# A change to a kernel

A Trainium2 kernel in raw Bass. Each change is traced through the code before it is run; then its result is given, and at the end why.

## The inputs

From the reference program:

~~~python
kernel_name = 'mk_seq_postln_d1_jaxref_r8_8a362b'
~~~

The reference program's inputs, by name, type and shape:

~~~text
L0_attn_x: float32 [16, 512, 128]
L0_attn_Wq: float32 [128, 128]
L0_attn_bq: float32 [128]
L0_attn_Wk: float32 [128, 128]
L0_attn_bk: float32 [128]
L0_attn_Wv: float32 [128, 128]
L0_attn_bv: float32 [128]
L0_attn_Wo: float32 [128, 128]
L0_attn_bo: float32 [128]
L0_attn_Wks: float32 [128]
L0_attn_bks: float32 []
L0_ffn_gate_w: float32 [8, 128]
L0_ffn_w1: float32 [8, 128, 128]
L0_ffn_w2: float32 [8, 128, 128]
L0_ffn_w3: float32 [8, 128, 128]
L0_ffn_w1s: float32 [1, 128, 128]
L0_ffn_w2s: float32 [1, 128, 128]
L0_ffn_w3s: float32 [1, 128, 128]
~~~

## The kernel

This version passes the check below. Parts that the changes do not touch are left out, as marked.

~~~python
from contextlib import ExitStack
import numpy as np
import concourse.bass as bass
from concourse import mybir
ALU = mybir.AluOpType
ACT = mybir.ActivationFunctionType
F32 = mybir.dt.float32
BF16 = mybir.dt.bfloat16
F32R = mybir.dt.float32r
AX_X = mybir.AxisListType.X
P = 128
B, T, C = 16, 512, 128
HEADS = 16
HS = C // HEADS
KEEP = 64
QB = 64
NBLK = T // QB
NCAND = NBLK - 1
EXPERTS = 8
NE = EXPERTS + 1
HIDDEN = 128
TILES = T // P
SCALE = 1.0 / HS ** 0.5
EPS = 1e-5
MASKED = -1e30
KVS = 2 * C + 1
PAIRS = HEADS // 2
GRP = 4
SHARED = EXPERTS
ORDER = [SHARED] + list(range(EXPERTS))
CONST_PARTS = [("ident", P), ("seen", P), ("future", P), ("future0", P), ("before", P),
# ... lines 32 to 48 left out
def post_ln_layer(nc, x, x_t, wq_t, bq, w_kvs, b_kvs, wo_t, bo, gate_t, w1, w3, w2, consts, out):
    gate_dram = nc.dram_tensor("gate_dram", (2, EXPERTS, T), F32, kind="Internal").ap()
    with ExitStack() as ctx:
        def sb(name, shape, dt=F32):
            return ctx.enter_context(nc.sbuf_tensor(name, shape, dt))
        def bank(name):
            return ctx.enter_context(nc.psum_tensor(name, [P, 512], F32))
        def sem(name):
            return ctx.enter_context(nc.semaphore(name))
        n_const = sum(w for _, w in CONST_PARTS)
        table = sb("table", [P, n_const])
        at, tables = 0, {}
# ... lines 61 to 100 left out
        z1 = sb("z1", [P, TILES, C])
        stats = sb("stats", [P, TILES, 6])
        mv = sb("mv", [P, TILES, 2])
# ... lines 104 to 109 left out
        x1t = sb("x1t", [P, 2, T])
        lmax = sb("lmax", [P, TILES])
        lsub = sb("lsub", [P, TILES, EXPERTS])
        lexp = sb("lexp", [P, TILES, EXPERTS])
        lsum = sb("lsum", [P, TILES])
        linv = sb("linv", [P, TILES])
        score = sb("score", [P, TILES, EXPERTS])
        better = sb("better", [P, TILES, EXPERTS, EXPERTS])
        equal = sb("equal", [P, TILES, EXPERTS, EXPERTS])
        rank8 = sb("rank8", [P, TILES, EXPERTS])
# ... lines 120 to 128 left out
        z2 = sb("z2", [P, TILES, C])
        w_in = gate_b[:].rearrange("p e t -> p (e t)")[:, 0:2 * NE * HIDDEN].rearrange(
            "p (w e h) -> p w e h", w=2, e=NE)
        stats2 = sb("stats2", [P, TILES, 6])
        mv2 = sb("mv2", [P, TILES, 2])
        rstd2 = sb("rstd2", [P, TILES])
        y_sb = sb("y_sb", [P, 2, TILES, C])
# ... lines 136 to 138 left out
        bank_o = bank("bank_o")
        bank_m = bank("bank_m")
        bank_g = bank("bank_g")
        bank_u = bank("bank_u")
# ... lines 143 to 163 left out
        y_done = sem("y_done")
        x1t_done = sem("x1t_done")
        logit_done = sem("logit_done")
        gatet_done = sem("gatet_done")
# ... lines 168 to 173 left out
        exp_done = sem("exp_done")
        x1t_ready = sem("x1t_ready")
        lexp_ready = sem("lexp_ready")
        gate_rows_ready = sem("gate_rows_ready")
# ... lines 178 to 187 left out
        attn_ready = sem("attn_ready")
        z1_ready = sem("z1_ready")
        stats_done = sem("stats_done")
        mv_ready = sem("mv_ready")
        x1_ready = sem("x1_ready")
        gate_step = sem("gate_step")
        lsub_ready = sem("lsub_ready")
        gate_ready = sem("gate_ready")
        gated_done = sem("gated_done")
        hid_ready = sem("hid_ready")
        z2_ready = sem("z2_ready")
        stats2_done = sem("stats2_done")
        mv2_ready = sem("mv2_ready")
        waited = sem("waited")
        y_ready = sem("y_ready")
# ... lines 203 to 209 left out
        N_WEIGHTS = 12
        N_MASKED = 2 * NBLK
        PART = NBLK // 2
        QBD_DMAS = 2 * HEADS
        def wait(eng, s, count):
            if not (isinstance(count, int) and count <= 0):
                eng.wait_ge(s, count)
        class Seq:
            def __init__(self, n, half, d=0):
                self.n, self.half = n + (half + d) // 2, (half + d) % 2
                self.b = 2 * self.n + self.half
        LOOP_FROM, LOOP_TO = 2, B - 2
        def steps(eng, step):
            def peeled(b):
                step(b // 2, b % 2, lambda d: 0 <= b + d < B)
            for b in range(LOOP_FROM):
                peeled(b)
            with eng.Fori(0, (LOOP_TO - LOOP_FROM) // 2) as i:
                for half in range(2):
                    step(i + LOOP_FROM // 2, half, lambda d: True)
            for b in range(LOOP_TO, B + 2):
                peeled(b)
        block = ctx.enter_context(nc.Block())
        @block.sync
        def _(sp):
            loads = [(table[:], consts), (wq_sb[:], wq_t), (bq_sb[:], bq), (wkvs_sb[:], w_kvs),
                     (bias_all[:], b_kvs.to_broadcast([P, KVS])),
                     (bias_new[KEEP:P, :], b_kvs.to_broadcast([P - KEEP, KVS])),
                     (wo_sb[:], wo_t), (bo_sb[:], bo.to_broadcast([P, C])), (gate_w[:], gate_t),
                     (w_in[:, 0], w1), (w_in[:, 1], w3), (w2_sb[:], w2)]
            def load_xt(s):
                sp.dma_start(xt_sb[:, s.half, :], x_t[s.b]).then_inc(xt_in[s.half], 16)
            def load_xn(s):
                sp.dma_start(xn_sb[:, s.half, :, :],
                             x[s.b].rearrange("(t p) c -> p t c", p=P)).then_inc(xn_in[s.half], 16)
            def hold(s, count):
                wait(sp, s, count)
                sp.sem_inc(waited, 1)
            def spread_queries(s, part):
                blocks = slice(part * PART, (part + 1) * PART)
                for src, dst in ((q_sb, qbd), (qb_sb, qbd_bf)):
                    for h in range(HEADS):
                        rows = slice(h * HS, (h + 1) * HS)
                        sp.dma_start(dst[rows, blocks, h, :],
                                     src[rows, s.half, :].rearrange("p (k q) -> p k q", q=QB)[:, blocks, :]
                                     ).then_inc(qbd_in[part], 16)
# ... lines 256 to 264 left out
            def step(n, half, has):
                now, nxt, prev, prev2 = Seq(n, half), Seq(n, half, 1), Seq(n, half, -1), Seq(n, half, -2)
                if has(0):
                    hold(b_done, N_MASKED * now.b)
                    spread_queries(now, 1)
                if has(1):
                    hold(kv_done, NCAND * now.b)
                    load_xt(nxt)
                    hold(z1_ready, TILES * now.b)
                    load_xn(nxt)
                    hold(q_ready, nxt.b + 1)
                    hold(b_done, N_MASKED * now.b + NBLK)
                    spread_queries(nxt, 0)
                if has(-2):
                    hold(y_ready, prev2.b + 1)
                    sp.dma_start(out[prev2.b].rearrange("(t p) c -> p t c", p=P),
                                 y_sb[:, prev2.half, :, :]).then_inc(y_out[prev2.half], 16)
            steps(sp, step)
            for half in range(2):
                sp.wait_ge(y_out[half], 16 * (B // 2) + 16)
        @block.gpsimd
        def _(pool):
# ... lines 287 to 293 left out
            def scale_x(s, n):
                if n == 1:
                    pool.wait_ge(gate_in, 16 * s.b + 16)
                    wait(pool, x_lo_ready, NE * s.b)
                else:
                    pool.wait_ge(x_lo_ready, NE * s.b + n)
                pool.tensor_tensor(xe[:], x1t[:, s.half, :], gate_b[:, ORDER[n], :], ALU.mult).then_inc(xe_ready, 1)
            def split_x(s, n):
                src = x1t[:, s.half, :] if n == 0 else xe[:]
                half_ = (s.half + n) % 2
                pool.wait_ge(x_hi_ready, NE * s.b + n + 1)
                pool.tensor_tensor(x_lo[:, half_, :], src, x_hi[:, half_, :], ALU.subtract).then_inc(x_lo_ready, 1)
            def gates_to_dram(s):
                pool.wait_ge(gate_rows_ready, s.b + 1)
                pool.sem_inc(waited, 1)
                pool.dma_start(gate_dram[s.half], gate_rows[:]).then_inc(gate_out, 16)
            def gates_to_all(s):
                pool.wait_ge(gate_out, 16 * s.b + 16)
                wait(pool, xe_ready, EXPERTS * s.b)
                pool.sem_inc(waited, 1)
                pool.dma_start(gate_b[:].rearrange("p e t -> p (e t)"),
                               gate_dram[s.half].rearrange("e t -> (e t)").partition_broadcast(P)
                               ).then_inc(gate_in, 16)
            def step(n, half, has):
                now, prev, prev2 = Seq(n, half), Seq(n, half, -1), Seq(n, half, -2)
                for k in range(NBLK):
                    if k < 5 and has(-2):
                        scale_x(prev2, k + 3)
                        split_x(prev2, k + 3)
                    if k == 0 and has(0):
                        pool.wait_ge(xn_in[now.half], 16 * now.n + 16)
                        pool.tensor_tensor(xn_sb[:, now.half], xn_sb[:, now.half],
                                           bo_sb[:].unsqueeze(1).to_broadcast([P, TILES, C]),
                                           ALU.add).then_inc(res_ready, 1)
                    if k == 2 and has(-1):
                        pool.wait_ge(mv_ready, prev.b + 1)
                        pool.tensor_tensor(var[:], mv[:, :, 1], eps[:], ALU.add).then_inc(var_done, 1)
                        pool.wait_ge(var_done, prev.b + 1)
                        pool.tensor_tensor(rstd[:], var[:], minus_half[:], ALU.pow).then_inc(rstd_ready, 1)
                    if k == 4 and has(-2):
                        scale_x(prev2, 8)
                        split_x(prev2, 8)
                    if k == 5 and has(-1):
                        gates_to_dram(prev)
                        split_x(prev, 0)
                        gates_to_all(prev)
                    if k == 6 and has(-1):
                        scale_x(prev, 1)
                        split_x(prev, 1)
                    if k == 6 and has(-2):
                        pool.wait_ge(mv2_ready, prev2.b + 1)
                        pool.tensor_tensor(var2[:], mv2[:, :, 1], eps[:], ALU.add).then_inc(var2_done, 1)
                        pool.wait_ge(var2_done, prev2.b + 1)
                        pool.tensor_tensor(rstd2[:], var2[:], minus_half[:], ALU.pow).then_inc(rstd2_ready, 1)
                    if k == 7 and has(-1):
                        scale_x(prev, 2)
                        split_x(prev, 2)
            steps(pool, step)
        @block.tensor
        def _(pe):
            def mm(out_, lhs, rhs, start=True, stop=True):
                return pe.matmul(out_, lhs, rhs, start=start, stop=stop, skip_group_check=True)
            m_reader = [None]
            def use_bank_m(reader, count_after):
                if m_reader[0]:
                    pe.wait_ge(*m_reader[0])
                m_reader[0] = (reader, count_after)
            def queries(s):
                pe.wait_ge(xt_in[s.half], 16 * s.n + 16)
                use_bank_m(q_ready, s.b + 1)
                mm(bank_m[:], wq_sb[:], xt_sb[:, s.half, :]).then_inc(q_done, 1)
            def project(s, c):
                wait(pe, mask_ready, NCAND * s.b + c - 1)
                if c == 1:
                    mm(bank_kv[:, 0:KVS], xt_sb[:, s.half, 0:P], wkvs_sb[:]).then_inc(kv_done, 1)
                    return
                mm(bank_kv[KEEP:P, 0:KVS], xt_sb[:, s.half, QB * c:QB * (c + 1)], wkvs_sb[:])
                pe.wait_ge(perm_ready, (NCAND - 1) * s.b + c - 1)
                mm(bank_kv[0:KEEP, 0:KVS], perm[:], kvs[:, c - 2, :]).then_inc(kv_done, 1)
            def turn(s, c):
                pe.wait_ge(kvs_ready, NCAND * s.b + c)
                pe.transpose(bank_kv[:, 3 * P:4 * P], kvs[:, c - 1, 2 * C:KVS].to_broadcast([P, P]), ident)
                use_bank_m(kt_ready, NCAND * s.b + c)
                pe.transpose(bank_m[:, 0:P], kvs[:, c - 1, 0:C], ident).then_inc(tp_done, 1)
            def count(s, c):
                pe.wait_ge(beats_ready, NCAND * s.b + c)
                mm(bank_kv[:, 3 * P:4 * P], seen_bf[:], beats[:], stop=False)
                mm(bank_kv[:, 3 * P:4 * P], ident_bf[:], future_bf[:], start=False).then_inc(count_done, 1)
            def logits_a(s, k, g):
                c = max(k, 1) - 1
                if k % PART == 0 and g == 0:
                    pe.wait_ge(qbd_in[k // PART], QBD_DMAS * 16 * (s.b + 1))
                if k == 0 and g == 0:
                    pe.wait_ge(kt_ready, NCAND * s.b + 1)
                if k > 0 and g == 0:
                    pe.wait_ge(mask_ready, NCAND * s.b + k)
                    pe.wait_ge(kt_ready, NCAND * s.b + k)
                wait(pe, max_ready, N_MASKED * s.b + 2 * k + g)
                mm(bank_a[:], ident_bf[:], mask[:, k, :].unsqueeze(1).to_broadcast([P, 4, P]), stop=False)
                for p in range(4):
                    last = mm(bank_a[:, p * P:(p + 1) * P],
                              qbd_bf[:, k, 8 * g + 2 * p:8 * g + 2 * p + 2, :].rearrange("p h q -> p (h q)"),
                              kt_bf[:, c, :], start=False, stop=p == 3)
                last.then_inc(a_done, 1)
            def logits_b(s, k, g):
                c = max(k, 1) - 1
                wait(pe, exp_done, N_MASKED * s.b + 2 * k + g)
                mm(bank_b[:], kt[:, c, :], qbd[:, k, 8 * g:8 * g + 8, :].rearrange("p h q -> p (h q)"),
                   stop=False)
                mm(bank_b[:], mask[:, k, :], ident_bf[:].unsqueeze(1).to_broadcast([P, 4, P]),
                   start=False, stop=False)
                pe.wait_ge(max_ready, N_MASKED * s.b + 2 * k + g + 1)
                for p in range(4):
                    last = mm(bank_b[:, p * P:(p + 1) * P],
                              rowmax[:, k % 2, 4 * g + p:4 * g + p + 1].to_broadcast([P, P]),
                              negid_bf[:], start=False, stop=p == 3)
                last.then_inc(b_done, 1)
            def values(s, k):
                c = max(k, 1) - 1
                wait(pe, attn_ready, NBLK * s.b + k)
                pe.wait_ge(vals_ready, NCAND * s.b + c + 1)
                pe.wait_ge(exp_done, N_MASKED * s.b + 2 * k + 2)
                if k == 0:
                    pe.wait_ge(weighted, s.b + 1)
                for col in range(2):
                    for pair in range(2):
                        for g in range(GRP):
                            rows = slice(32 * g, 32 * g + 32)
                            lhs = ones_pair[:, pair, :] if col else vals[:, c, pair, rows]
                            h = 4 * g + 2 * pair
                            last = mm(bank_o[rows, P * col:P * (col + 1)], lhs,
                                      probs[:, k % 2, h:h + 2, :].rearrange("p h q -> p (h q)"),
                                      start=col == 0 and pair == 0, stop=pair == 1)
                last.then_inc(o_done, 1)
            def project_out(s, j):
                pe.wait_ge(attn_ready, NBLK * s.b + 2 * j + 2)
                use_bank_m(z1_ready, TILES * s.b + j + 1)
                for h in range(2):
                    last = mm(bank_m[:, 0:C], attn[:, h].rearrange("p k q -> p (k q)"), wo2[:, h, :],
                              start=h == 0, stop=h == 1)
                last.then_inc(y_done, 1)
            def turn_x1(s):
                pe.wait_ge(x1_ready, s.b + 1)
                use_bank_m(x1t_ready, s.b + 1)
                for t in range(TILES):
                    last = pe.transpose(bank_m[:, t * P:(t + 1) * P], x1[:, s.half, t, :], ident)
                last.then_inc(x1t_done, 1)
            def gate_logits(s):
                pe.wait_ge(x1t_ready, s.b + 1)
                use_bank_m(lsub_ready, s.b + 1)
                for t in range(TILES):
                    last = mm(bank_m[:, EXPERTS * t:EXPERTS * (t + 1)], x1t[:, s.half, t * P:(t + 1) * P], gate_w[:])
                last.then_inc(logit_done, 1)
            def turn_gates(s):
                pe.wait_ge(gate_ready, s.b + 1)
                use_bank_m(gate_rows_ready, s.b + 1)
                for t in range(TILES):
                    last = pe.transpose(bank_m[0:EXPERTS, t * P:(t + 1) * P], gate[:, t, :], ident)
                last.then_inc(gatet_done, 1)
            def up(s, n):
                e = ORDER[n]
                wait(pe, hid_ready, NE * s.b + n)
                pe.wait_ge(x_lo_ready, NE * s.b + n + 1)
                if isinstance(s.b, int) and s.b == 0 and n == 0:
                    pe.wait_ge(w_lo_ready, 1)
                hi, lo = x_hi[:, (s.half + n) % 2, :], x_lo[:, (s.half + n) % 2, :]
                for w, (bank_, done) in enumerate(((bank_g, g_done), (bank_u, u_done))):
                    mm(bank_[:], w_hi[:, w, e, :], hi, stop=False)
                    mm(bank_[:], w_hi[:, w, e, :], lo, start=False, stop=False)
                    mm(bank_[:], w_lo[:, w, e, :], hi, start=False).then_inc(done, 1)
            def down(s, n):
                e = ORDER[n]
                pe.wait_ge(hid_ready, NE * s.b + n + 1)
                if n == 0:
                    wait(pe, z2_ready, s.b)
                for t in range(TILES):
                    last = mm(bank_f[:, t * C:(t + 1) * C], hid[:, (s.half + n) % 2, t * P:(t + 1) * P], w2_sb[:, e, :],
                              start=n == 0 and t == 0, stop=n == NE - 1)
                if n == NE - 1:
                    last.then_inc(ffn_done, 1)
            pe.wait_ge(weights_in, 16 * N_WEIGHTS)
            pe.wait_ge(tables_ready, 1)
            queries(Seq(0, 0))
            project(Seq(0, 0), 1)
            turn(Seq(0, 0), 1)
            def step(n, half, has):
                now, nxt, prev, prev2 = Seq(n, half), Seq(n, half, 1), Seq(n, half, -1), Seq(n, half, -2)
                if has(0):
                    m_reader[0] = (kt_ready, NCAND * now.b + 1)
                for k in range(NBLK):
                    if has(0):
                        logits_a(now, k, 0)
                    if k < 6 and has(-2):
                        up(prev2, k + 2)
                    if k >= 6 and has(-1):
                        up(prev, k - 6)
                    if has(0):
                        logits_a(now, k, 1)
                    if k == 4 and has(-1):
                        gate_logits(prev)
                    if k == 5 and has(-1):
                        turn_gates(prev)
                    if has(0) and k > 0:
                        logits_b(now, k - 1, 0)
                    if has(-1) and k == 0:
                        logits_b(prev, NBLK - 1, 0)
                    if has(0) and k < NCAND:
                        count(now, k + 1)
                    if k < 6 and has(-2):
                        down(prev2, k + 1)
                    if k == 6 and has(-2):
                        down(prev2, 8)
                    if k == 7 and has(-1):
                        down(prev, 0)
                    if has(0) and k > 0:
                        logits_b(now, k - 1, 1)
                    if has(-1) and k == 0:
                        logits_b(prev, NBLK - 1, 1)
                    if has(0) and k + 2 <= NCAND:
                        project(now, k + 2)
                    if has(1) and k == NBLK - 1:
                        project(nxt, 1)
                    if k in (4, 6) and has(0):
                        project_out(now, k // 2 - 2)
                    if k in (0, 2) and has(-1):
                        project_out(prev, k // 2 + 2)
                    if k == 5 and has(-2):
                        up(prev2, 8)
                        down(prev2, 7)
                    if k >= 2 and has(0):
                        values(now, k - 2)
                    if k < 2 and has(-1):
                        values(prev, NBLK - 2 + k)
                    if has(0) and k + 2 <= NCAND:
                        turn(now, k + 2)
                    if has(1) and k == NBLK - 1:
                        turn(nxt, 1)
                    if k == 3 and has(-1):
                        turn_x1(prev)
                    if k == 4 and has(1):
                        queries(nxt)
            steps(pe, step)
        @block.scalar
        def _(act):
            act.wait_ge(weights_in, 16 * N_WEIGHTS)
            def queries(s):
                act.wait_ge(q_done, s.b + 1)
                act.activation(q_sb[:, s.half, :], bank_m[:], ACT.Identity, bias=bq_sb[:])
                act.activation(qb_sb[:, s.half, :], bank_m[:], ACT.Identity, bias=bq_sb[:]).then_inc(q_ready, 1)
            def pair_values(s, c):
                act.wait_ge(kvs_ready, NCAND * s.b + c)
                for pair in range(2):
                    last = act.activation(
                        vals[:, c - 1, pair].rearrange("p (g r i) -> p g r i", g=GRP, r=2)[:, :, pair, :],
                        kvs[:, c - 1, C:2 * C].rearrange("p (g r i) -> p g r i", g=GRP, r=2)[:, :, pair, :], ACT.Copy)
                last.then_inc(vals_ready, 1)
            def keys(s, c):
                act.wait_ge(tp_done, NCAND * s.b + c)
                act.activation(kt_bf[:, c - 1, :], bank_m[:, 0:P], ACT.Copy)
                act.activation(kt[:, c - 1, :], bank_m[:, 0:P], ACT.Copy).then_inc(kt_ready, 1)
            def exps(s, k, g):
                act.wait_ge(b_done, N_MASKED * s.b + 2 * k + g + 1)
                act.activation(probs[:, k % 2, 8 * g:8 * g + 8, :].rearrange("p h q -> p (h q)"),
                               bank_b[:], ACT.Exp, scale=SCALE).then_inc(exp_done, 1)
            def tanh(s, n):
                act.wait_ge(g_done, NE * s.b + n + 1)
                act.activation(tanh_g[:], bank_g[:], ACT.Tanh, scale=0.5).then_inc(tanh_done, 1)
            def upper_x(s, n):
                wait(act, u_done, NE * s.b + n - 1)
                if n > 0:
                    act.wait_ge(xe_ready, EXPERTS * s.b + n)
                else:
                    act.wait_ge(x1t_ready, s.b + 1)
                src = x1t[:, s.half, :] if n == 0 else xe[:]
                act.activation(x_hi[:, (s.half + n) % 2, :], src, ACT.Copy).then_inc(x_hi_ready, 1)
            act.activation(w_hi[:], w_in, ACT.Copy).then_inc(w_hi_ready, 1)
            queries(Seq(0, 0))
            pair_values(Seq(0, 0), 1)
            keys(Seq(0, 0), 1)
            def step(n, half, has):
                now, nxt, prev, prev2 = Seq(n, half), Seq(n, half, 1), Seq(n, half, -1), Seq(n, half, -2)
                for k in range(NBLK):
                    if k < 6 and has(-2):
                        tanh(prev2, k + 2)
                    if k >= 6 and has(-1):
                        tanh(prev, k - 6)
                    if k < 5 and has(-2):
                        upper_x(prev2, k + 3)
                    if k == 4 and has(-1):
                        act.wait_ge(lsub_ready, prev.b + 1)
                        act.activation(lexp[:], lsub[:], ACT.Exp).then_inc(lexp_ready, 1)
                    for g in range(2):
                        if has(0) and k > 0:
                            exps(now, k - 1, g)
                        if has(-1) and k == 0:
                            exps(prev, NBLK - 1, g)
                        if k == 5 and g == 0 and has(-1):
                            act.wait_ge(gatet_done, prev.b + 1)
                            act.activation(gate_rows[:], bank_m[0:EXPERTS, :], ACT.Copy).then_inc(gate_rows_ready, 1)
                    if has(0) and k + 2 <= NCAND:
                        pair_values(now, k + 2)
                        keys(now, k + 2)
                    if has(1) and k == NBLK - 1:
                        pair_values(nxt, 1)
                        keys(nxt, 1)
                    if k == 3 and has(-1):
                        act.wait_ge(x1t_done, prev.b + 1)
                        act.activation(x1t[:, prev.half, :], bank_m[:], ACT.Copy).then_inc(x1t_ready, 1)
                    if k == 4 and has(1):
                        queries(nxt)
                    if k == 4 and has(-2):
                        upper_x(prev2, 8)
                    if k == 5 and has(-2):
                        tanh(prev2, 8)
                    if k == 5 and has(-1):
                        upper_x(prev, 0)
                    if k >= 6 and has(-1):
                        upper_x(prev, k - 5)
            steps(act, step)
        @block.vector
        def _(dve):
            dve.memset(qbd_bf[:], 0.0).then_inc(zeroed, 1)
            dve.memset(vals[:], 0.0)
            dve.memset(ones_pair[:], 0.0).then_inc(ones_zeroed, 1)
            dve.memset(bias_new[0:KEEP, :], 0.0)
            dve.wait_ge(ones_zeroed, 1)
            for pair in range(2):
                dve.memset(ones_pair[:, pair, 16 * pair:16 * pair + 16], 1.0)
            dve.wait_ge(weights_in, 16 * N_WEIGHTS)
            dve.tensor_copy(ident_bf[:], ident)
            dve.tensor_scalar(negid_bf[:], ident, -1.0, None, ALU.mult)
            dve.tensor_copy(seen_bf[:], tables["seen"])
            dve.tensor_copy(future_bf[:], tables["future"])
            dve.tensor_scalar(mask[:, 0, :], tables["future0"], MASKED, None, ALU.mult)
            for h in range(2):
                last = dve.tensor_scalar(wo2[:, h, :], wo_sb[:], tables["odd"][:, h:h + 1], None, ALU.mult)
            last.then_inc(tables_ready, 1)
            def candidates(s, c):
                dve.wait_ge(kv_done, NCAND * s.b + c)
                bias = bias_all if c == 1 else bias_new
                dve.tensor_tensor(kvs[:, c - 1, :], bank_kv[:, 0:KVS], bias[:], ALU.add).then_inc(kvs_ready, 1)
            def ranks(s, c):
                dve.wait_ge(tp_done, NCAND * s.b + c)
                own = kvs[:, c - 1, 2 * C:KVS]
                dve.scalar_tensor_tensor(ties[:], bank_kv[:, 3 * P:4 * P], own, tables["before"],
                                         ALU.is_equal, ALU.mult).then_inc(ties_done, 1)
                dve.wait_ge(ties_done, NCAND * s.b + c)
                dve.scalar_tensor_tensor(beats[:], bank_kv[:, 3 * P:4 * P], own, ties[:],
                                         ALU.is_lt, ALU.add, accum_out=wins[:]).then_inc(beats_ready, 1)
                if c < NCAND:
                    dve.wait_ge(beats_ready, NCAND * s.b + c)
                    dve.tensor_scalar(perm[:], tables["slot"], wins[:], None, ALU.is_equal).then_inc(perm_ready, 1)
            def masks(s, c):
                dve.wait_ge(count_done, NCAND * s.b + c)
                dve.tensor_scalar(mask[:, c, :], bank_kv[:, 3 * P:4 * P], KEEP - 0.5, MASKED,
                                  ALU.is_ge, ALU.mult).then_inc(mask_ready, 1)
            def maxima(s, k, g):
                dve.wait_ge(a_done, N_MASKED * s.b + 2 * k + g + 1)
                dve.tensor_reduce(rowmax[:, k % 2, 4 * g:4 * g + 4],
                                  bank_a[:].rearrange("p (a j) -> p a j", a=4), AX_X, ALU.max).then_inc(max_ready, 1)
            def weigh(s):
                dve.wait_ge(exp_done, N_MASKED * s.b + 2)
                e = probs[0:QB, 0, :, :]
                dve.tensor_tensor(e, e, tables["times"][0:QB, :].unsqueeze(1).to_broadcast([QB, HEADS, QB]),
                                  ALU.mult).then_inc(weighted, 1)
            def normalise(s, k):
                dve.wait_ge(o_done, NBLK * s.b + k + 1)
                dve.reciprocal(rden[:].rearrange("p h q -> p (h q)"), bank_o[:, P:2 * P]).then_inc(rden_done, 1)
                dve.wait_ge(rden_done, NBLK * s.b + k + 1)
                dve.tensor_tensor(attn[:, :, k % 2, :], bank_o[:, 0:P].rearrange("p (h q) -> p h q", h=2),
                                  rden[:], ALU.mult).then_inc(attn_ready, 1)
            def residual(s, j):
                dve.wait_ge(y_done, TILES * s.b + j + 1)
                if j == 0:
                    dve.wait_ge(res_ready, s.b + 1)
                dve.tensor_tensor(z1[:, j, :], bank_m[:, 0:C], xn_sb[:, s.half, j, :], ALU.add).then_inc(z1_ready, 1)
            def layernorm_stats(s, z, z_sem, z_count, st, st_sem, mv_, mv_sem):
                dve.wait_ge(z_sem, z_count)
                for t in range(TILES):
                    dve.bn_stats(st[:, t, :], z[:, t, :]).then_inc(st_sem, 1)
                dve.wait_ge(st_sem, TILES * s.b + TILES)
                dve.sem_inc(waited, 1)
                for t in range(TILES):
                    last = dve.bn_aggr(mv_[:, t, :], st[:, t, :])
                last.then_inc(mv_sem, 1)
            def layernorm_apply(s, z, mv_, rstd_, rstd_sem, dst, dst_sem):
                dve.wait_ge(rstd_sem, s.b + 1)
                for t in range(TILES):
                    last = dve.tensor_scalar(dst[:, s.half, t, :], z[:, t, :], mv_[:, t, 0:1], rstd_[:, t:t + 1],
                                             ALU.subtract, ALU.mult)
                last.then_inc(dst_sem, 1)
            over_e = [P, TILES, EXPERTS]
            over_ee = [P, TILES, EXPERTS, EXPERTS]
            def gates_shift(s):
                logits = bank_m[:, 0:TILES * EXPERTS].rearrange("p (t e) -> p t e", e=EXPERTS)
                dve.wait_ge(logit_done, s.b + 1)
                dve.tensor_reduce(lmax[:], logits, AX_X, ALU.max).then_inc(gate_step, 1)
                dve.wait_ge(gate_step, 9 * s.b + 1)
                dve.tensor_tensor(lsub[:], logits, lmax[:].unsqueeze(2).to_broadcast(over_e),
                                  ALU.subtract).then_inc(lsub_ready, 1)
            def gates(s):
                at = [1]
                def step_of(ins):
                    at[0] += 1
                    ins.then_inc(gate_step, 1)
                    dve.wait_ge(gate_step, 9 * s.b + at[0])
                dve.wait_ge(lexp_ready, s.b + 1)
                step_of(dve.tensor_reduce(lsum[:], lexp[:], AX_X, ALU.add))
                step_of(dve.reciprocal(linv[:], lsum[:]))
                step_of(dve.tensor_tensor(score[:], lexp[:], linv[:].unsqueeze(2).to_broadcast(over_e), ALU.mult))
                other = score[:].unsqueeze(2).to_broadcast(over_ee)
                own = score[:].unsqueeze(3).to_broadcast(over_ee)
                step_of(dve.tensor_tensor(equal[:], other, own, ALU.is_equal))
                step_of(dve.tensor_tensor(equal[:].rearrange("p t e f -> p t (e f)"),
                                          equal[:].rearrange("p t e f -> p t (e f)"),
                                          tables["lower8"].unsqueeze(1).to_broadcast([P, TILES, EXPERTS ** 2]),
                                          ALU.mult))
                step_of(dve.tensor_tensor(better[:], other, own, ALU.is_gt))
                step_of(dve.tensor_tensor(better[:], better[:], equal[:], ALU.add))
                step_of(dve.tensor_reduce(rank8[:], better[:], AX_X, ALU.add))
                dve.scalar_tensor_tensor(gate[:], rank8[:], 1.5, score[:], ALU.is_lt, ALU.mult).then_inc(gate_ready, 1)
            def hidden(s, n):
                dve.wait_ge(tanh_done, NE * s.b + n + 1)
                dve.scalar_tensor_tensor(gated[:], tanh_g[:], 1.0, bank_g[:],
                                         ALU.add, ALU.mult).then_inc(gated_done, 1)
                dve.wait_ge(u_done, NE * s.b + n + 1)
                dve.wait_ge(gated_done, NE * s.b + n + 1)
                dve.scalar_tensor_tensor(hid[:, (s.half + n) % 2, :], gated[:], 0.5, bank_u[:],
                                         ALU.mult, ALU.mult).then_inc(hid_ready, 1)
            candidates(Seq(0, 0), 1)
            ranks(Seq(0, 0), 1)
            def step(n, half, has):
                now, nxt, prev, prev2 = Seq(n, half), Seq(n, half, 1), Seq(n, half, -1), Seq(n, half, -2)
                for k in range(NBLK):
                    if has(0):
                        maxima(now, k, 0)
                    if has(0):
                        maxima(now, k, 1)
                    if k == 4 and has(-1):
                        gates_shift(prev)
                    if k < 6 and has(-2):
                        hidden(prev2, k + 2)
                    if has(0) and k < NCAND:
                        masks(now, k + 1)
                    if k >= 6 and has(-1):
                        hidden(prev, k - 6)
                    if k == 3 and has(-1):
                        layernorm_apply(prev, z1, mv, rstd, rstd_ready, x1, x1_ready)
                    if k == 7 and has(-2):
                        dve.wait_ge(y_out[prev2.half], 16 * prev2.n + 16)
                        dve.sem_inc(waited, 1)
                        layernorm_apply(prev2, z2, mv2, rstd2, rstd2_ready, y_sb, y_ready)
                    if k == 1 and has(0):
                        weigh(now)
                    if has(0) and k + 2 <= NCAND:
                        candidates(now, k + 2)
                    if has(1) and k == NBLK - 1:
                        candidates(nxt, 1)
                    if k in (4, 6) and has(0):
                        residual(now, k // 2 - 2)
                    if k in (0, 2) and has(-1):
                        residual(prev, k // 2 + 2)
                    if k == 5 and has(-2):
                        hidden(prev2, 8)
                    if k >= 2 and has(0):
                        normalise(now, k - 2)
                    if k < 2 and has(-1):
                        normalise(prev, NBLK - 2 + k)
                    if has(0) and k + 2 <= NCAND:
                        ranks(now, k + 2)
                    if has(1) and k == NBLK - 1:
                        ranks(nxt, 1)
                    if k == 4 and has(-1):
                        gates(prev)
                    if k == 2 and has(-1):
                        layernorm_stats(prev, z1, z1_ready, TILES * prev.b + TILES, stats, stats_done, mv, mv_ready)
                    if k == 6 and has(-2):
                        dve.wait_ge(ffn_done, prev2.b + 1)
                        dve.tensor_tensor(z2[:], bank_f[:].rearrange("p (t c) -> p t c", c=C), x1[:, prev2.half],
                                          ALU.add).then_inc(z2_ready, 1)
                        layernorm_stats(prev2, z2, z2_ready, prev2.b + 1, stats2, stats2_done, mv2, mv2_ready)
            steps(dve, step)
def kernel(**inputs):
    import concourse.bacc as bacc
    from concourse.bass_utils import run_bass_kernel_spmd
    a = {k.replace("L0_", ""): np.asarray(v) for k, v in inputs.items()}
    experts = {n: np.concatenate([a[f"ffn_{n}"], a[f"ffn_{n}s"]]) for n in ("w1", "w3", "w2")}
    arrays = {
        "x": a["attn_x"],
        "x_t": a["attn_x"].transpose(0, 2, 1),
        "wq_t": a["attn_Wq"].T,
        "bq": a["attn_bq"][:, None],
        "w_kvs": np.concatenate([a["attn_Wk"].T, a["attn_Wv"].T, a["attn_Wks"][:, None]], axis=1),
        "b_kvs": np.concatenate([a["attn_bk"], a["attn_bv"], a["attn_bks"].reshape(1)])[None, :],
        "wo_t": a["attn_Wo"].T,
        "bo": a["attn_bo"][None, :],
        "gate_t": a["ffn_gate_w"].T,
        "w1": experts["w1"].transpose(1, 0, 2),
        "w3": experts["w3"].transpose(1, 0, 2),
        "w2": experts["w2"].transpose(1, 0, 2),
        "consts": shape_constants(),
    }
    nc = bacc.Bacc("TRN2", target_bir_lowering=False, num_devices=1)
    arrays = {f"in_{n}": np.ascontiguousarray(v) for n, v in arrays.items()}
    args = [nc.dram_tensor(n, v.shape, mybir.dt.from_np(v.dtype), kind="ExternalInput").ap() for n, v in arrays.items()]
    args.append(nc.dram_tensor("out_y", (B, T, C), F32, kind="ExternalOutput").ap())
    post_ln_layer(nc, *args)
    r = run_bass_kernel_spmd(nc, [arrays], core_ids=[0])
    return r.results[0]["out_y"]
~~~

## The check

Each version is built for the chip and then run in the instruction-level simulator with its race detector on. The run must end, and the outputs must be finite and agree with the reference within bounds. A version can fail by a data race, a semaphore race, a deadlock, NaN or inf, wrong values, a read of memory that it has not written, or a refusal by the build. The simulator fills memory that was never written with NaN and refuses most reads of bytes that still belong to an earlier tile.

## Change 1, to the kernel above

~~~diff
--- before.py
+++ after.py
@@ -340,7 +340,7 @@
                     if k == 6 and has(-1):
                         scale_x(prev, 1)
                         split_x(prev, 1)
-                    if k == 6 and has(-2):
+                    if k == 7 and has(-2):
                         pool.wait_ge(mv2_ready, prev2.b + 1)
                         pool.tensor_tensor(var2[:], mv2[:, :, 1], eps[:], ALU.add).then_inc(var2_done, 1)
                         pool.wait_ge(var2_done, prev2.b + 1)
@@ -483,14 +483,18 @@
                 for k in range(NBLK):
                     if has(0):
                         logits_a(now, k, 0)
+                    if k == 4 and has(-1):
+                        gate_logits(prev)
                     if k < 6 and has(-2):
                         up(prev2, k + 2)
                     if k >= 6 and has(-1):
                         up(prev, k - 6)
+                    if k in (4, 6) and has(0):
+                        project_out(now, k // 2 - 2)
+                    if k in (0, 2) and has(-1):
+                        project_out(prev, k // 2 + 2)
                     if has(0):
                         logits_a(now, k, 1)
-                    if k == 4 and has(-1):
-                        gate_logits(prev)
                     if k == 5 and has(-1):
                         turn_gates(prev)
                     if has(0) and k > 0:
@@ -501,35 +505,31 @@
                         count(now, k + 1)
                     if k < 6 and has(-2):
                         down(prev2, k + 1)
+                    if k == 5 and has(-2):
+                        up(prev2, 8)
+                        down(prev2, 7)
                     if k == 6 and has(-2):
                         down(prev2, 8)
                     if k == 7 and has(-1):
                         down(prev, 0)
+                    if k >= 2 and has(0):
+                        values(now, k - 2)
+                    if k < 2 and has(-1):
+                        values(prev, NBLK - 2 + k)
+                    if k == 3 and has(-1):
+                        turn_x1(prev)
+                    if has(0) and k + 2 <= NCAND:
+                        project(now, k + 2)
+                    if has(1) and k == NBLK - 1:
+                        project(nxt, 1)
                     if has(0) and k > 0:
                         logits_b(now, k - 1, 1)
                     if has(-1) and k == 0:
                         logits_b(prev, NBLK - 1, 1)
                     if has(0) and k + 2 <= NCAND:
-                        project(now, k + 2)
-                    if has(1) and k == NBLK - 1:
-                        project(nxt, 1)
-                    if k in (4, 6) and has(0):
-                        project_out(now, k // 2 - 2)
-                    if k in (0, 2) and has(-1):
-                        project_out(prev, k // 2 + 2)
-                    if k == 5 and has(-2):
-                        up(prev2, 8)
-                        down(prev2, 7)
-                    if k >= 2 and has(0):
-                        values(now, k - 2)
-                    if k < 2 and has(-1):
-                        values(prev, NBLK - 2 + k)
-                    if has(0) and k + 2 <= NCAND:
                         turn(now, k + 2)
                     if has(1) and k == NBLK - 1:
                         turn(nxt, 1)
-                    if k == 3 and has(-1):
-                        turn_x1(prev)
                     if k == 4 and has(1):
                         queries(nxt)
             steps(pe, step)
@@ -590,21 +590,21 @@
                         if k == 5 and g == 0 and has(-1):
                             act.wait_ge(gatet_done, prev.b + 1)
                             act.activation(gate_rows[:], bank_m[0:EXPERTS, :], ACT.Copy).then_inc(gate_rows_ready, 1)
+                        if k == 5 and g == 0 and has(-2):
+                            tanh(prev2, 8)
+                        if k == 3 and g == 0 and has(-1):
+                            act.wait_ge(x1t_done, prev.b + 1)
+                            act.activation(x1t[:, prev.half, :], bank_m[:], ACT.Copy).then_inc(x1t_ready, 1)
                     if has(0) and k + 2 <= NCAND:
                         pair_values(now, k + 2)
                         keys(now, k + 2)
                     if has(1) and k == NBLK - 1:
                         pair_values(nxt, 1)
                         keys(nxt, 1)
-                    if k == 3 and has(-1):
-                        act.wait_ge(x1t_done, prev.b + 1)
-                        act.activation(x1t[:, prev.half, :], bank_m[:], ACT.Copy).then_inc(x1t_ready, 1)
                     if k == 4 and has(1):
                         queries(nxt)
                     if k == 4 and has(-2):
                         upper_x(prev2, 8)
-                    if k == 5 and has(-2):
-                        tanh(prev2, 8)
                     if k == 5 and has(-1):
                         upper_x(prev, 0)
                     if k >= 6 and has(-1):
@@ -691,26 +691,27 @@
                 dve.wait_ge(gate_step, 9 * s.b + 1)
                 dve.tensor_tensor(lsub[:], logits, lmax[:].unsqueeze(2).to_broadcast(over_e),
                                   ALU.subtract).then_inc(lsub_ready, 1)
-            def gates(s):
-                at = [1]
-                def step_of(ins):
-                    at[0] += 1
-                    ins.then_inc(gate_step, 1)
-                    dve.wait_ge(gate_step, 9 * s.b + at[0])
+            def gate_chain(s, ins, at):
+                ins.then_inc(gate_step, 1)
+                dve.wait_ge(gate_step, 9 * s.b + at)
+            def pairs_of(s):
+                return (score[:].unsqueeze(2).to_broadcast(over_ee), score[:].unsqueeze(3).to_broadcast(over_ee))
+            def gates_softmax(s):
                 dve.wait_ge(lexp_ready, s.b + 1)
-                step_of(dve.tensor_reduce(lsum[:], lexp[:], AX_X, ALU.add))
-                step_of(dve.reciprocal(linv[:], lsum[:]))
-                step_of(dve.tensor_tensor(score[:], lexp[:], linv[:].unsqueeze(2).to_broadcast(over_e), ALU.mult))
-                other = score[:].unsqueeze(2).to_broadcast(over_ee)
-                own = score[:].unsqueeze(3).to_broadcast(over_ee)
-                step_of(dve.tensor_tensor(equal[:], other, own, ALU.is_equal))
-                step_of(dve.tensor_tensor(equal[:].rearrange("p t e f -> p t (e f)"),
-                                          equal[:].rearrange("p t e f -> p t (e f)"),
-                                          tables["lower8"].unsqueeze(1).to_broadcast([P, TILES, EXPERTS ** 2]),
-                                          ALU.mult))
-                step_of(dve.tensor_tensor(better[:], other, own, ALU.is_gt))
-                step_of(dve.tensor_tensor(better[:], better[:], equal[:], ALU.add))
-                step_of(dve.tensor_reduce(rank8[:], better[:], AX_X, ALU.add))
+                gate_chain(s, dve.tensor_reduce(lsum[:], lexp[:], AX_X, ALU.add), 2)
+                gate_chain(s, dve.reciprocal(linv[:], lsum[:]), 3)
+                gate_chain(s, dve.tensor_tensor(score[:], lexp[:], linv[:].unsqueeze(2).to_broadcast(over_e),
+                                                ALU.mult), 4)
+                other, own = pairs_of(s)
+                gate_chain(s, dve.tensor_tensor(equal[:], other, own, ALU.is_equal), 5)
+                ee = equal[:].rearrange("p t e f -> p t (e f)")
+                gate_chain(s, dve.tensor_tensor(ee, ee, tables["lower8"].unsqueeze(1).to_broadcast(
+                    [P, TILES, EXPERTS ** 2]), ALU.mult), 6)
+            def gates_choose(s):
+                other, own = pairs_of(s)
+                gate_chain(s, dve.tensor_tensor(better[:], other, own, ALU.is_gt), 7)
+                gate_chain(s, dve.tensor_tensor(better[:], better[:], equal[:], ALU.add), 8)
+                gate_chain(s, dve.tensor_reduce(rank8[:], better[:], AX_X, ALU.add), 9)
                 dve.scalar_tensor_tensor(gate[:], rank8[:], 1.5, score[:], ALU.is_lt, ALU.mult).then_inc(gate_ready, 1)
             def hidden(s, n):
                 dve.wait_ge(tanh_done, NE * s.b + n + 1)
@@ -727,32 +728,34 @@
                 for k in range(NBLK):
                     if has(0):
                         maxima(now, k, 0)
+                    if k == 4 and has(-1):
+                        gates_shift(prev)
+                    if k == 5 and has(-1):
+                        gates_choose(prev)
+                    if k == 7 and has(-2):
+                        layernorm_stats(prev2, z2, z2_ready, prev2.b + 1, stats2, stats2_done, mv2, mv2_ready)
+                    if k in (4, 6) and has(0):
+                        residual(now, k // 2 - 2)
+                    if k in (0, 2) and has(-1):
+                        residual(prev, k // 2 + 2)
                     if has(0):
                         maxima(now, k, 1)
-                    if k == 4 and has(-1):
-                        gates_shift(prev)
                     if k < 6 and has(-2):
                         hidden(prev2, k + 2)
-                    if has(0) and k < NCAND:
-                        masks(now, k + 1)
                     if k >= 6 and has(-1):
                         hidden(prev, k - 6)
+                    if k == 2 and has(-1):
+                        layernorm_stats(prev, z1, z1_ready, TILES * prev.b + TILES, stats, stats_done, mv, mv_ready)
                     if k == 3 and has(-1):
                         layernorm_apply(prev, z1, mv, rstd, rstd_ready, x1, x1_ready)
+                    if k == 4 and has(-1):
+                        gates_softmax(prev)
                     if k == 7 and has(-2):
                         dve.wait_ge(y_out[prev2.half], 16 * prev2.n + 16)
                         dve.sem_inc(waited, 1)
                         layernorm_apply(prev2, z2, mv2, rstd2, rstd2_ready, y_sb, y_ready)
-                    if k == 1 and has(0):
-                        weigh(now)
-                    if has(0) and k + 2 <= NCAND:
-                        candidates(now, k + 2)
-                    if has(1) and k == NBLK - 1:
-                        candidates(nxt, 1)
-                    if k in (4, 6) and has(0):
-                        residual(now, k // 2 - 2)
-                    if k in (0, 2) and has(-1):
-                        residual(prev, k // 2 + 2)
+                    if has(0) and k < NCAND:
+                        masks(now, k + 1)
                     if k == 5 and has(-2):
                         hidden(prev2, 8)
                     if k >= 2 and has(0):
@@ -760,18 +763,19 @@
                     if k < 2 and has(-1):
                         normalise(prev, NBLK - 2 + k)
                     if has(0) and k + 2 <= NCAND:
+                        candidates(now, k + 2)
+                    if has(1) and k == NBLK - 1:
+                        candidates(nxt, 1)
+                    if k == 1 and has(0):
+                        weigh(now)
+                    if has(0) and k + 2 <= NCAND:
                         ranks(now, k + 2)
                     if has(1) and k == NBLK - 1:
                         ranks(nxt, 1)
-                    if k == 4 and has(-1):
-                        gates(prev)
-                    if k == 2 and has(-1):
-                        layernorm_stats(prev, z1, z1_ready, TILES * prev.b + TILES, stats, stats_done, mv, mv_ready)
                     if k == 6 and has(-2):
                         dve.wait_ge(ffn_done, prev2.b + 1)
                         dve.tensor_tensor(z2[:], bank_f[:].rearrange("p (t c) -> p t c", c=C), x1[:, prev2.half],
                                           ALU.add).then_inc(z2_ready, 1)
-                        layernorm_stats(prev2, z2, z2_ready, prev2.b + 1, stats2, stats2_done, mv2, mv2_ready)
             steps(dve, step)
 def kernel(**inputs):
     import concourse.bacc as bacc
~~~

### Trace

1. Hunks in order.
 - Pool: `var2`/`rstd2` (`mv2_ready`, `var2_done`, `rstd2_ready`) move from k=6 to k=7.
 - PE: `gate_logits` and `project_out` (`bank_m`) move ahead of `logits_a(k,1)`. `up(8)`/`down(7)` (`bank_g`, `bank_u`, `bank_f`), `values` (`bank_o`), `turn_x1` (`bank_m`) and `project` (`bank_kv`) move ahead of `logits_b(k-1,1)`.
 - ACT: `tanh(prev2,8)` and the `x1t` copy move between the two `exps`.
 - DVE: `gates` splits into `gates_softmax` (k=4) and `gates_choose` (k=5), with literal `gate_step` counts.
 - DVE order: `residual` goes early, `masks` later, `candidates` after `normalise`, `weigh` after `candidates`, z2 statistics to k=7.

2. `gate_step` counts. `gates_shift` increments once and waits 9b+1. Softmax adds five, waiting 9b+2 to 9b+6; choose adds three, waiting 9b+7 to 9b+9. The total is 9, matching the base 9*s.b of the next sequence. Each dependent read follows a wait: `score` at 4, `equal` at 6, `better` at 8, `rank8` at 9. `over_ee` is defined before `pairs_of`. Nothing printed writes `score` or `equal` between k=4 and k=5, so the split holds.

3. Does the reordered `bank_m` chain still name the right reader? Middle step:
 - Entry is `(kt_ready, 7b+1)`, which is the last use, `turn(nxt,1)`, of the step before.
 - k=0: `project_out(prev,2)`, then `turn(2)`, which waits `z1_ready`. k=1: `turn(3)`. k=2: `project_out(prev,3)`, `turn(4)`.
 - k=3: `turn_x1`, then `turn(5)`, which waits `x1t_ready`.
 - k=4: `gate_logits` waits kt 5; `project_out(now,0)` waits `lsub_ready`; `turn(6)` waits z1 4b+1; `queries(nxt)` waits kt 6.
 - k=5: `turn_gates` waits `q_ready`; `turn(7)` waits `gate_rows_ready`. k=6: `project_out(now,1)` waits kt 7. k=7: `turn(nxt,1)` waits z1 4b+2.
 Every TensorE write therefore follows the completed read of the previous contents. At b=16 the entry reader is z1 62, from step 15 k=6, which is also right.

4. k=4 as a possible cycle. PE: `logits_a(4,0)`, `gate_logits`, `up(prev2,6)`, `project_out(now,0)`, `logits_a(4,1)`. DVE: `maxima(4,0)`, `gates_shift`, `residual(now,0)`, `maxima(4,1)`, `hidden(6)`, `gates_softmax`, `masks(5)`. `project_out` needs `attn_ready` 8b+2, given by `normalise(1)` at k=3. `up(6)` needs `hidden(5)` and `split_x(6)`, both from k=3. ACT does `tanh(6)`, `upper_x(7)` (up to `up(5)` done, `scale_x(7)`), then `lexp`, which waits `lsub_ready`. None of these needs `logits_b(3,*)` or `mask_ready` 5, so `gates_softmax` gets `lexp_ready` and `masks(5)` follows `count(5)`.

5. k=3. DVE applies layernorm before `masks(4)`. `rstd_ready` comes from Pool k=2, after statistics at DVE k=2, whose `z1_ready` needs `residual(prev,3)` just before. That needs `project_out(prev,3)` on attn count 8, which `normalise(prev,7)` gave at k=1. PE then does `logits_b(2,0)`, `count(4)`, `turn_x1`, `project(5)`, `logits_b(2,1)`, `turn(5)`. ACT does `exps(2,0)`, the copy, `exps(2,1)`, `keys(5)`. The orders agree: `turn_x1` precedes what `exps(2,1)` waits for.

6. k=5. PE: `logits_a(5,0)`, `up(7)`, `logits_a(5,1)`, `turn_gates`, `logits_b(4,0)`, `count(6)`, `down(6)`, `up(8)`, `down(7)`, `values(3)`, `project(7)`, `logits_b(4,1)`, `turn(7)`. ACT: `tanh(7)`, `exps(4,0)`, gate rows, `tanh(8)`, `exps(4,1)`. DVE: `maxima(5,0)`, `gates_choose`, `maxima(5,1)`, `hidden(7)`, `masks(6)`, `hidden(8)`. `up(8)` waits `hid_ready` for `hidden(7)`, which needs only `tanh(7)` and `up(7)`. `x_lo_ready` 9 comes from Pool k=4 after `upper_x(8)` at ACT k=4. Could `tanh(8)` overwrite `tanh_g` under `hidden(7)`? It waits `g_done` of `up(8)`, which follows `wait(pe, hid_ready, NE * s.b + n)`. The slot of `hid` that `hidden(8)` writes was read by `down(6)`, earlier on PE than `up(8)`; the Trainium skill, "TensorE: Matmul & The Clock Gate", states that matmuls complete in program order.

7. k=6 and k=7. `up(prev,0)` needs `split_x(prev,0)` from Pool k=5, fed by gate rows and `upper_x(prev,0)`; both finish in ACT k=5. `residual(now,1)` follows. `down(prev2,8)` gives `ffn_done`, then z2 at the end of DVE k=6, then `down(prev,0)` at k=7. Statistics at DVE k=7 give `mv2_ready`; Pool reaches that wait after `split_x(prev,1)`, whose `upper_x(prev,1)` is ACT k=6. Before the apply, DVE runs `hidden(prev,1)`, needing `up(prev,1)` on `x_lo` count 2, already from Pool k=6. Then `rstd2_ready` arrives; no edge points back. Step b=17 runs the same pieces with only has(-2), and `k == 7` is still reached.

8. `bank_kv`, one bank shared by PE and DVE. `project(k+2)` waits `mask_ready` k+1, the last DVE read of the count. `turn` waits `kvs_ready`; `count` waits `beats_ready`. `project` now stands before `logits_b(k-1,1)`, and `masks(k+1)` needs only `count(k+1)`, earlier on PE. `perm` is rewritten only after `tp_done` of c, behind the project that read it. The bank is serialised.

9. `values` and `probs`. `values(k-2)` waits `exp_done` through 2(k-2)+2, satisfied by ACT's step k-1. Its slot is rewritten by `exps(k)`, behind `logits_b(k)` at iteration k+1, later on PE. `values(now,0)` at k=2 waits `weighted`; `weigh` at DVE k=1 needs `exps(0,1)`, from `logits_b(0,1)` after `project(3)`. That PE stretch needs `masks(2)`, earlier on DVE; ACT's `exps` precede `pair_values(3)`. `bank_o` is rewritten only on `attn_ready`. `normalise(k-2)` before `candidates(k+2)` agrees with `values` before `project`.

10. `attn` slots: `normalise(2)` at k=4 overwrites block 0, after `residual(now,0)` waited `y_done`. The same holds for `normalise(prev,6)` after `residual(prev,2)` at k=0. SP's holds on `b_done`, `kv_done`, `z1_ready` and `q_ready` all refer to counts PE and DVE reach without later SP loads. The DVE `y_out` wait rests partly on left-out lines, but its position and count do not change. No operand changes engine or memory.

11. Weighing: no cycle, missing wait or wrong count was found. The riskiest new access is the early `tanh(prev2,8)` on `tanh_g` and `bank_g`, closed by the `hid_ready` wait in `up`; next is `project_out` right after `gate_logits`, closed by the `lsub_ready` reader in `use_bank_m`. The forecast is a pass.

Verdict before the run: it passes the check (chance of passing: 90 in 100).

### Result

The version passed the check.

## Why change 1 passed

A near version deadlocked:

~~~text
DeadlockException: Deadlock detected!
simulate(): machine quiescent with 25 timeline(s) still parked — deadlock:
  core 0 I-1678: parked on SemWait { wait: SyncWait { sync_type: semaphore, id: 135, ant_name: Some("x1t_ready"), wait_mode: sem_ge_imm, wait_value: Some(1), wait_reg: None }, receive_overhead_ns: 29 }
  core 0 I-216: parked on SemWait { wait: SyncWait { sync_type: semaphore, id: 131, ant_name: Some("q_ready"), wait_mode: sem_ge_imm, wait_value: Some(3), wait_reg: None }, receive_overhead_ns: 0 }
[cut]
~~~

From that version to this one:

~~~diff
--- before.py
+++ after.py
@@ -591,4 +591,9 @@
                             act.wait_ge(gatet_done, prev.b + 1)
                             act.activation(gate_rows[:], bank_m[0:EXPERTS, :], ACT.Copy).then_inc(gate_rows_ready, 1)
+                        if k == 5 and g == 0 and has(-2):
+                            tanh(prev2, 8)
+                        if k == 3 and g == 0 and has(-1):
+                            act.wait_ge(x1t_done, prev.b + 1)
+                            act.activation(x1t[:, prev.half, :], bank_m[:], ACT.Copy).then_inc(x1t_ready, 1)
                     if has(0) and k + 2 <= NCAND:
                         pair_values(now, k + 2)
@@ -597,13 +602,8 @@
                         pair_values(nxt, 1)
                         keys(nxt, 1)
-                    if k == 3 and has(-1):
-                        act.wait_ge(x1t_done, prev.b + 1)
-                        act.activation(x1t[:, prev.half, :], bank_m[:], ACT.Copy).then_inc(x1t_ready, 1)
                     if k == 4 and has(1):
                         queries(nxt)
                     if k == 4 and has(-2):
                         upper_x(prev2, 8)
-                    if k == 5 and has(-2):
-                        tanh(prev2, 8)
                     if k == 5 and has(-1):
                         upper_x(prev, 0)
~~~

The tightest place is k=3 of a middle step. PE issues `turn_x1(prev)` and then `turn(now, 5)`. In `turn`, `use_bank_m(kt_ready, ...)` waits for the reader recorded by `turn_x1`, which is `x1t_ready` at prev.b + 1. Only after that wait does PE run the transpose that increments `tp_done`. ACT's `keys(now, 5)` waits for that increment.

The passing version places the `x1t` copy under `if k == 3 and g == 0 and has(-1)`, before `keys`, so the ring stays open.

The near version copied after `keys`. PE waited for the copy, and ACT, ahead of the copy, waited for `tp_done`. The message fits the first trip, now.b = 1: I-1678 is parked on `x1t_ready` ≥ 1, the wait that PE meets first in `turn` (ACT's own wait on it, in `upper_x`, stands behind the copy), and I-216 on `q_ready` ≥ 3 is likely SP's `hold(q_ready, nxt.b + 1)`, a follower. The message names no pair.

The moved `tanh(prev2, 8)` opens a second ring (not run alone). At k=5 DVE runs `hidden(prev2, 8)` before `candidates(now, 7)`. With the tanh after `pair_values(now, 7)`, ACT would wait for `kvs_ready` while DVE waited for `tanh_done`.

The rule comes from the code: each queue blocks at its own wait, and the orders of the queues must form no ring.

On a chip. No chip run of this version is shown, and a pass in the simulator leaves that open.

The trace in hindsight. The forecast was right. Steps 3, 5 and 6 decided it. Step 3 records that `turn(5)` "waits `x1t_ready`", and step 5 lists the copy before `keys(5)`. However, step 5 closes on `exps(2,1)` and never joins the two into the ring through `tp_done`. Step 6 lists `tanh(8)` early and checks `tanh_g` and `hid`, but not `pair_values(7)` against `hidden(8)`. Step 11 names `tanh_g`/`bank_g` and `project_out` as riskiest, and neither is the near version's ring.

One detail of step 10 is false: it counts `q_ready` among the counts that PE and DVE reach, but ACT's `queries` increments it. The forecast does not turn on it.

Step 10 leaned partly on left-out lines for `y_out`. The pass settles for the simulator that this wait is met and that no other ring or race was found.

To carry over. When PE work on a shared bank is moved ahead of another use of that bank, check that the engine reading the first result does so before it waits for the second. When DVE work is reordered, check the same against each ACT result it waits for.
